# A change to a kernel

A Trainium2 kernel in Tile for eight cores. Each change is traced through the code before it is run; then its result is given, and at the end why.

## The inputs

From the reference program:

~~~python
kernel_name = 'mk_decoder_postln_d1_seqx_r4_db32fb'
~~~

The reference program's inputs, by name, type and shape, before any split over the cores:

~~~text
x: bfloat16 [8, 256, 256]
ctx_1024: bfloat16 [8, 120, 256]
L0_attn_Wq: bfloat16 [256, 1024]
L0_attn_Wk: bfloat16 [256, 1024]
L0_attn_Wv: bfloat16 [256, 1024]
L0_attn_Wo: bfloat16 [1024, 256]
L0_attn_bo: bfloat16 [256]
L0_xattn_Wq: bfloat16 [256, 256]
L0_xattn_Wk: bfloat16 [256, 256]
L0_xattn_Wv: bfloat16 [256, 256]
L0_xattn_gru_wih: bfloat16 [768, 256]
L0_xattn_gru_whh: bfloat16 [768, 256]
L0_xattn_gru_bih: bfloat16 [768]
L0_xattn_gru_bhh: bfloat16 [768]
L0_xattn_slot_norm_w: bfloat16 [256]
L0_xattn_input_norm_w: bfloat16 [256]
L0_ffn_gate_w: bfloat16 [256, 8]
L0_ffn_gate_b: bfloat16 [8]
L0_ffn_sh_w1: bfloat16 [256, 1024]
L0_ffn_sh_b1: bfloat16 [1024]
L0_ffn_sh_w2: bfloat16 [1024, 256]
L0_ffn_sh_b2: bfloat16 [256]
L0_ffn_ew1: bfloat16 [8, 256, 1024]
L0_ffn_eb1: bfloat16 [8, 1024]
L0_ffn_ew2: bfloat16 [8, 1024, 256]
L0_ffn_eb2: bfloat16 [8, 256]
~~~

## The kernel

This version passes the check below.

~~~python
import numpy as np
import ml_dtypes
import concourse.bass as bass
import concourse.tile as tile
from concourse import mybir
from concourse.libnrt import PhysicalAddress, get_dma_mask_from_physical, logical_to_physical_core_id
BF = mybir.dt.bfloat16
F32 = mybir.dt.float32
ACT = mybir.ActivationFunctionType
ALU = mybir.AluOpType
AX = mybir.AxisListType
B8 = ("core_a", "core_b", "hbm")
def input_shard_spec():
    return {"x": (B8, None, None), "ctx_1024": (B8, None, None)}
def _consts():
    c = np.zeros((128, 1290), np.float32)
    c[:, 0:128] = np.eye(128)
    i = np.arange(128)
    c[:, 128:256] = np.where(i[None, :] > (i % 64)[:, None], -1e9, 0.0)
    c[:, 264:392] = i[None, :] == (i % 64)[:, None]
    c[:, 392:520] = i[None, :] == (i % 64)[:, None] + 64
    c[:, 256:264] = -1.0 * ((i[:, None] % 64) == np.arange(8)[None, :])
    c[:, 520:648] = 1.0 / 256
    hi = np.float32(ml_dtypes.bfloat16(1e-6))
    lo = np.float32(ml_dtypes.bfloat16(np.float32(1e-6) - hi))
    c[:, 1289] = 1.0 + i
    c[120, 1288] = hi
    c[121, 1288] = lo
    c[:, 1032:1160] = np.eye(128) - 1.0 / 256
    c[:, 1160:1288] = -1.0 / 256
    c[:, 776:904] = i[:, None] <= i[None, :]
    c[:, 904:1032] = 1.0 + i[None, :]
    c[:, 648:776] = 2.0 * np.eye(128)
    return c.astype(ml_dtypes.bfloat16)
def kernel(tc, ins, outs):
    nc = tc.nc
    out = outs[0]
    V, S, T, G, SY = nc.vector, nc.scalar, nc.tensor, nc.gpsimd, nc.sync
    PE, EACT, EDVE, EPOOL = mybir.EngineType.PE, mybir.EngineType.Activation, mybir.EngineType.DVE, mybir.EngineType.Pool
    LNEXP = "natural_log_exp_and_others"
    EXPT = "exp_and_others"
    ARS = "abs_reciprocal_sqrt_and_small"
    GELU = "gelu_apprx_tanh_and_others"
    with (
        tc.sbuf_pool(name="w", bufs=1) as wp,
        tc.sbuf_pool(name="t", bufs=1) as tp,
        tc.sbuf_pool(name="r", bufs=2) as rp,
        tc.psum_pool(name="ps", bufs=8) as pp,
        tc.tile_pool(name="dram", bufs=1, space=bass.MemoryType.DRAM) as dp,
    ):
        at_pool = tc.sbuf_pool(name="at", bufs=1)
        ap = at_pool.__enter__()
        def bank(dt=F32):
            return pp.tile([128, 512] if dt == F32 else [128, 1024], dt, tag="bank", name="bank")
        xT = wp.tile([128, 2, 256], BF, name="xT")
        SY.dma_start_transpose(out=xT[:], in_=ins["x"][0])
        wq = ap.tile([128, 2, 1024], BF, name="wq")
        wk = ap.tile([128, 2, 1024], BF, name="wk")
        wv = ap.tile([128, 2, 1024], BF, name="wv")
        def kxn(name):
            return ins[name][:, :].rearrange("(c p) n -> p c n", p=128)
        S.dma_start(out=wq[:, :, 0:256], in_=kxn("L0_attn_Wq")[:, :, 0:256])
        S.dma_start(out=wk[:, :, 0:256], in_=kxn("L0_attn_Wk")[:, :, 0:256])
        S.dma_start(out=wv[:, :, 0:512], in_=kxn("L0_attn_Wv")[:, :, 0:512])
        ctab = nc.inline_tensor(_consts(), name="ctab")
        cst = wp.tile([128, 1288], BF, name="cst")
        SY.dma_start(out=cst[:, 0:520], in_=ctab[:, 0:520])
        ident = cst[:, 0:128]
        maskS = cst[:, 128:256]
        sel8 = cst[:, 256:264]
        idA, idB = cst[:, 264:392], cst[:, 392:520]
        mean1 = cst[:, 520:648]
        ident2 = cst[:, 648:776]
        upper = cst[:, 776:904]
        iota1 = cst[:, 904:1032]
        identC, negM = cst[:, 1032:1160], cst[:, 1160:1288]
        S.preload_act_table_set(LNEXP)
        zero_w = wp.tile([128, 256], BF, name="zero_w")
        V.memset(zero_w[:], 0.0)
        eps = wp.tile([128, 2], F32, name="eps")
        V.memset(eps[:, 0:1], 1e-5)
        V.memset(eps[:, 1:2], 1e-6)
        epsL, epsR = eps[:, 0:1], eps[:, 1:2]
        def rsqrt(o, i, e, scale=1.0):
            S.activation(o, i, ACT.Abs_reciprocal_sqrt, bias=e, scale=scale)
        def wtile(name, rows, cols):
            return wp.tile([128, rows // 128, cols], BF, name=name.replace("L0_", ""))
        for g in range(1, 4):
            cs = slice(g * 256, (g + 1) * 256)
            SY.dma_start(out=wq[:, :, cs], in_=kxn("L0_attn_Wq")[:, :, cs])
            SY.dma_start(out=wk[:, :, cs], in_=kxn("L0_attn_Wk")[:, :, cs])
            if g == 1:
                SY.dma_start(out=cst[:, 520:1288], in_=ctab[:, 520:1288])
        ctx = wp.tile([128, 256], BF, name="ctx")
        SY.dma_start(out=ctx[0:120, :], in_=ins["ctx_1024"][0])
        bcol = wp.tile([128, 2, 2], BF, name="bcol")
        xb = ap.tile([128, 2, 256], BF, name="xb")
        with nc.allow_non_contiguous_dma(reason="small per-partition vectors"):
            SY.dma_start(out=bcol[:, 0, :], in_=ins["L0_attn_bo"][:].rearrange("(c p) -> p c", p=128))
            SY.dma_start(out=bcol[:, 1, :], in_=ins["L0_ffn_sh_b2"][:].rearrange("(c p) -> p c", p=128))
        bcf = wp.tile([128, 2, 2], F32, name="bcf")
        def load(name, rows, cols):
            t = wtile(name, rows, cols)
            SY.dma_start(out=t[:], in_=kxn(name))
            return t
        wo = load("L0_attn_Wo", 1024, 256)
        woT = ap.tile([128, 2, 1024], BF, name="woT")
        SY.dma_start_transpose(out=woT[:], in_=ins["L0_attn_Wo"][:, :])
        SY.dma_start(out=wv[:, :, 512:1024], in_=kxn("L0_attn_Wv")[:, :, 512:1024])
        xwq = load("L0_xattn_Wq", 256, 256)
        xwk = load("L0_xattn_Wk", 256, 256)
        wvT = wp.tile([128, 2, 256], BF, name="wvT")
        wihT = wp.tile([128, 2, 768], BF, name="wihT")
        whhTs = [wp.tile([128, 2, 768], BF, name=f"whhT{i}") for i in range(3)]
        for dst, name in ((wvT, "L0_xattn_Wv"), (wihT, "L0_xattn_gru_wih"), (whhTs[0], "L0_xattn_gru_whh")):
            SY.dma_start_transpose(out=dst[:], in_=ins[name][:, :])
        ones_f = wp.tile([128, 256], BF, name="ones_f")
        V.memset(ones_f[:], 1.0)
        pads = wp.tile([128, 264], BF, name="pads")
        V.memset(pads[:], 0.0)
        bhn_p, gb_p = pads[:, 0:256], pads[:, 256:264]
        mts = []
        for g in range(4):
            m = wp.tile([128, 2, 128], BF, name=f"m{g}")
            G.memset(m[:], 0.0)
            mts.append(m)
        v_sb = ap.tile([128, 2, 16, 65], BF, name="v_sb")
        G.memset(v_sb[:, :, :, 64:65], 1.0)
        norms = wp.tile([128, 2, 2], BF, name="norms")
        rz_b = wp.tile([128, 1], BF, name="rz_b")
        slot_b = wp.tile([128, 1], BF, name="slot_b")
        slot = wp.tile([128, 1], F32, name="slot")
        VW = wp.tile([128, 768], BF, name="VW")
        G.memset(VW[96:128, :], 0.0)
        with nc.allow_non_contiguous_dma(reason="small per-partition vectors"):
            SY.dma_start(out=norms[:, 0, :], in_=ins["L0_xattn_slot_norm_w"][:].rearrange("(c p) -> p c", p=128))
            SY.dma_start(out=norms[:, 1, :], in_=ins["L0_xattn_input_norm_w"][:].rearrange("(c p) -> p c", p=128))
            SY.dma_start(out=rz_b[:], in_=ctab[:, 1288:1289])
            SY.dma_start(out=slot_b[:], in_=ctab[:, 1289:1290])
        SY.dma_start(out=VW[120:121, :], in_=ins["L0_xattn_gru_bih"][None, :])
        SY.dma_start(out=VW[121:122, 0:512], in_=ins["L0_xattn_gru_bhh"][None, 0:512])
        SY.dma_start(out=bhn_p[0:1, :], in_=ins["L0_xattn_gru_bhh"][None, 512:768])
        b1raw = wp.tile([128, 128], BF, name="b1raw")
        SY.dma_start(out=b1raw[0:64, :], in_=ins["L0_ffn_eb1"][:, :].rearrange("e (c p) -> (e c) p", p=128))
        SY.dma_start(out=b1raw[64:72, :], in_=ins["L0_ffn_sh_b1"][:].rearrange("(c p) -> c p", p=128))
        gw = wp.tile([128, 2, 8], BF, name="gw")
        SY.dma_start(out=gw[:], in_=ins["L0_ffn_gate_w"][:, :].rearrange("(c p) e -> p c e", p=128))
        SY.dma_start(out=gb_p[0:1, :], in_=ins["L0_ffn_gate_b"][None, :])
        w1s, w2s = [], []
        for e in range(9):
            a = wp.tile([128, 2, 1024], BF, name=f"w1_{e}")
            b = wp.tile([128, 8, 256], BF, name=f"w2_{e}")
            sa = ins["L0_ffn_sh_w1"][:, :] if e == 0 else ins["L0_ffn_ew1"][e - 1]
            sb = ins["L0_ffn_sh_w2"][:, :] if e == 0 else ins["L0_ffn_ew2"][e - 1]
            SY.dma_start(out=a[:], in_=sa.rearrange("(c p) n -> p c n", p=128))
            SY.dma_start(out=b[:], in_=sb.rearrange("(c p) n -> p c n", p=128))
            w1s.append(a)
            w2s.append(b)
            if e == 0:
                b2b = wp.tile([128, 8, 256], BF, name="b2b")
                SY.dma_start(out=b2b[:], in_=ins["L0_ffn_eb2"][:, :].unsqueeze(0).to_broadcast([128, 8, 256]))
        attn_t = wp.tile([128, 256], BF, name="attn_t")
        G.memset(attn_t[96:128, :], 1.0)
        e_t = wp.tile([128, 256], BF, name="e_t")
        G.memset(e_t[96:128, :], 1.0)
        qT = ap.tile([128, 8, 256], BF, name="qT")
        kT = ap.tile([128, 8, 256], BF, name="kT")
        attnT = wp.tile([128, 8, 256], BF, name="attnT")
        EO = (slice(0, 64), slice(64, 128))
        st = [dict() for _ in range(4)]
        def xpose():
            dm0 = bank()
            for _ in range(13):
                T.matmul(dm0[:, 0:256], zero_w[:, 0:128], zero_w[:], start=True, stop=True)
        def QK(g):
            for w, dst, cp in ((wq, qT, S.copy), (wk, kT, S.copy if g else V.tensor_copy)):
                ps = bank()
                for u in range(2):
                    hp = 2 * g + u
                    for c in range(2):
                        T.matmul(ps[:, u * 256:(u + 1) * 256], w[:, c, hp * 128:(hp + 1) * 128], xT[:, c, :], start=(c == 0), stop=(c == 1))
                cp(dst[:, 2 * g:2 * g + 2, :].rearrange("p c t -> p (c t)"), ps[:])
        def Vp(i):
            hf, t = divmod(i, 2)
            ps = bank()
            for c in range(2):
                T.matmul(ps[:], xT[:, c, t * 128:(t + 1) * 128], wv[:, c, hf * 512:(hf + 1) * 512], start=(c == 0), stop=(c == 1))
            (V.tensor_copy if i == 3 else S.copy)(v_sb[:, t, hf * 8:(hf + 1) * 8, 0:64], ps[:].rearrange("p (h d) -> p h d", h=8))
        def mask(g):
            st[g]["S"] = [(bank(), bank()) for _ in range(2)]
            for ic in range(2):
                n = 128 * (ic + 1)
                o3 = [st[g]["S"][ic][eo][:, 0:2 * n].rearrange("p (h j) -> p h j", h=2) for eo in range(2)]
                for eo in range(2):
                    T.matmul(o3[eo][:, :, n - 128:n], idA[EO[eo], :], maskS[EO[eo], :].unsqueeze(1).to_broadcast([64, 2, 128]), start=True, stop=False, skip_group_check=True)
                for eo in range(2):
                    T.matmul(o3[eo][:, :, n - 64:n], idB[EO[eo], :], maskS[EO[eo], 0:64].unsqueeze(1).to_broadcast([64, 2, 64]), start=False, stop=False, skip_group_check=True)
        def scores(g):
            for ic in range(2):
                n = 128 * (ic + 1)
                bks = st[g]["S"][ic]
                for u in range(2):
                    for eo in range(2):
                        T.matmul(bks[eo][:, u * n:(u + 1) * n], qT[EO[eo], 2 * g + u, ic * 128:(ic + 1) * 128], kT[EO[eo], 2 * g + u, 0:n], start=False, stop=True, skip_group_check=True)
        def red(g):
            for ic in range(2):
                n = 128 * (ic + 1)
                bks = st[g]["S"][ic]
                for eo in range(2):
                    V.tensor_reduce(mts[g][:, ic, eo * 64 + 2 * g:eo * 64 + 2 * g + 2], bks[eo][:, 0:2 * n].rearrange("p (h j) -> p h j", h=2), AX.X, ALU.max)
        def mtr(g):
            pm = bank(BF)
            for ic in range(2):
                T.transpose(pm[:, ic * 128:(ic + 1) * 128], mts[g][:, ic, :], ident)
            st[g]["mT"] = mT = rp.tile([128, 256], BF, name="mT")
            V.tensor_copy(mT[:], pm[:, 0:256])
        def exps(g):
            mT = st[g]["mT"]
            st[g]["PT"] = []
            for jc in range(2):
                n = 256 - 128 * jc
                bks = (bank(), bank())
                for u in range(2):
                    for eo in range(2):
                        T.matmul(bks[eo][:, u * n:(u + 1) * n], kT[EO[eo], 2 * g + u, jc * 128:(jc + 1) * 128], qT[EO[eo], 2 * g + u, 256 - n:256], start=True, stop=False)
                    for eo in range(2):
                        T.matmul(bks[eo][:, u * n:(u + 1) * n], sel8[EO[eo], 2 * g + u:2 * g + u + 1].to_broadcast([64, 128]), mT[EO[eo], 256 - n:256], start=False, stop=True)
                row = []
                for eo in range(2):
                    p = ap.tile([128, 2, n], BF, name=f"PT{jc}{eo}_{g}")
                    S.activation(p[:].rearrange("p h i -> p (h i)"), bks[eo][:, 0:2 * n], ACT.Exp, scale=0.125)
                    G.affine_select(p[:, :, 0:128], p[:, :, 0:128], pattern=[[0, 2], [1, 128]], compare_op=ALU.is_ge, fill=0.0, base=0, channel_multiplier=-1)
                    row.append(p)
                st[g]["PT"].append(row)
        def av(g):
            PT = st[g]["PT"]
            st[g]["an"] = an = rp.tile([128, 2, 256], BF, name="an")
            pos = (bank(), bank())
            for ic in range(2):
                po = pos[ic]
                for u in range(2):
                    for eo in range(2):
                        hh = 2 * u + eo
                        o = po[:, hh * 65:(hh + 1) * 65]
                        T.matmul(o, PT[0][eo][:, u, ic * 128:(ic + 1) * 128], v_sb[:, 0, 4 * g + hh, :], start=True, stop=(ic == 0))
                        if ic == 1:
                            T.matmul(o, PT[1][eo][:, u, :], v_sb[:, 1, 4 * g + hh, :], start=False, stop=True)
            st[g]["po"] = pos
        def avn(g):
            an, pos, rss = st[g]["an"], st[g]["po"], []
            for ic in range(2):
                rs = rp.tile([128, 4, 1], F32, name=f"rs{ic}")
                V.reciprocal(rs[:], pos[ic][:, 0:260].rearrange("p (h d) -> p h d", h=4)[:, :, 64:65])
                rss.append(rs)
            for ic in range(2):
                p3 = pos[ic][:, 0:260].rearrange("p (h d) -> p h d", h=4)
                V.tensor_tensor(an[:, ic, :].rearrange("p (h d) -> p h d", h=4), p3[:, :, 0:64], rss[ic][:].to_broadcast([128, 4, 64]), ALU.mult)
        def atr(g):
            an = st[g]["an"]
            pa = bank(BF)
            pa2 = bank(BF) if g == 3 else pa[:, 256:512]
            for u in range(2):
                for ic in range(2):
                    T.transpose((pa, pa2)[u][:, ic * 128:(ic + 1) * 128], an[:, ic, u * 128:(u + 1) * 128], ident)
            if g == 3:
                S.copy(attnT[:, 6, :], pa[:, 0:256])
                V.tensor_copy(attnT[:, 7, :], pa2[:, 0:256])
            else:
                S.copy(attnT[:, 2 * g:2 * g + 2, :].rearrange("p c t -> p (c t)"), pa[:, 0:512])
        pnT = tp.tile([128, 2, 120], BF, name="pnT")
        g_sb = tp.tile([128, 2, 256], BF, name="g_sb")
        A = wp.tile([128, 2, 128], BF, name="A")
        vpT = tp.tile([128, 2, 120], BF, name="vpT")
        b1 = wp.tile([128, 72], F32, name="b1")
        pn = tp.tile([128, 256], BF, name="pn")
        norm0 = tp.tile([128, 2], F32, name="norm0")
        def pre_pn():
            V.tensor_scalar(pn[0:120, :], ctx[0:120, :], cms[0:120, :], None, ALU.mult)
        cms = tp.tile([128, 1], F32, name="cms")
        def pre_ctx():
            csq = tp.tile([128, 256], F32, name="csq")
            S.activation(csq[0:120, :], ctx[0:120, :], ACT.Square, accum_out=cms[0:120, :])
            S.activation(cms[0:120, :], cms[0:120, :], ACT.Ln, bias=epsR[0:120, :], scale=1.0 / 256)
            S.activation(cms[0:120, :], cms[0:120, :], ACT.Exp, scale=-0.5)
        def pre_ctx2():
            pb = bank(BF)
            for c in range(2):
                T.transpose(pb[:, c * 128:c * 128 + 120], pn[0:120, c * 128:(c + 1) * 128], ident[0:120, 0:120])
            V.tensor_copy(norm0[:], norms[:, 0, :])
            for c in range(2):
                V.tensor_scalar(pnT[:, c, :], pb[:, c * 128:c * 128 + 120], norms[:, 1, c:c + 1], None, ALU.mult)
        def pre_G():
            pg = bank()
            for jc in range(2):
                for oc in range(2):
                    T.matmul(pg[:, jc * 256:(jc + 1) * 256], xwk[:, oc, jc * 128:(jc + 1) * 128], xwq[:, oc, :], start=(oc == 0), stop=(oc == 1))
            st[0]["pg"] = pg
        def pre_G2():
            V.tensor_copy(g_sb[:].rearrange("p c t -> p (c t)"), st[0]["pg"][:])
        def pre_A():
            st[1]["pA"] = pA = bank()
            for oc in range(2):
                for jc in range(2):
                    T.matmul(pA[:, 256 + oc * 128:256 + oc * 128 + 120], wvT[:, jc, oc * 128:(oc + 1) * 128], pnT[:, jc, :], start=(jc == 0), stop=(jc == 1))
            for c in range(2):
                for jc in range(2):
                    T.matmul(pA[:, c * 128:c * 128 + 120], g_sb[:, jc, c * 128:(c + 1) * 128], pnT[:, jc, :], start=(jc == 0), stop=(jc == 1))
        def pre_A2():
            pA = st[1]["pA"]
            V.tensor_copy(vpT[:], pA[:, 256:512].rearrange("p (c m) -> p c m", c=2)[:, :, 0:120])
            for c in range(2):
                V.tensor_scalar(A[:, c, 0:120], pA[:, c * 128:c * 128 + 120], norm0[:, c:c + 1], None, ALU.mult)
        def pre_whh0():
            G.tensor_scalar(whhTs[0][:, :, 512:768], whhTs[0][:, :, 512:768], 0.5, 0.0, ALU.mult, ALU.add)
        def pre_whh():
            for i in (1, 2):
                G.tensor_scalar(whhTs[i][:], whhTs[0][:], 0.5 ** i, 0.0, ALU.mult, ALU.add)
        def pre_VW(px, lo, hi, start):
            for oc in range(2):
                T.matmul(px, vpT[:, oc, :], wihT[:, oc, lo:hi], start=(start and oc == 0), stop=(oc == 1), skip_group_check=True)
        def pre_b1():
            px = bank(BF)
            T.transpose(px[:, 0:72], b1raw[0:72, :], ident[0:72, 0:72])
            return px
        wsum = tp.tile([128, 8], F32, name="wsum")
        def wmean():
            pw = bank()
            for hp in range(8):
                for c in range(2):
                    T.matmul(pw[:, hp:hp + 1], woT[:, c, hp * 128:(hp + 1) * 128], negM[:, 0:1], start=(c == 0), stop=(c == 1))
            st[0]["pw"] = pw
        def wmean2():
            V.tensor_copy(wsum[:], st[0]["pw"][:, 0:8])
        def center(hps, act=(), eng=V):
            for hp in act:
                S.activation(wo[:, hp, :], wo[:, hp, :], ACT.Identity, bias=wsum[:, hp:hp + 1])
            for hp in hps:
                eng.tensor_scalar(wo[:, hp, :], wo[:, hp, :], wsum[:, hp:hp + 1], 0.0, ALU.add, ALU.add)
        py = []
        def wo_part(hps, init=False):
            if init:
                py.extend((bank(), bank()))
            for c in range(2):
                o = py[c][:, 0:256]
                cs = slice(c * 128, (c + 1) * 128)
                if init:
                    for k in range(2):
                        T.matmul(o, identC if k == c else negM, xb[:, k, :], start=(k == 0), stop=False)
                for hp in hps:
                    T.matmul(o, wo[:, hp, cs], attnT[:, hp, :], start=False, stop=(hp == 7))
        def spin0(n):
            if n:
                dm = bank()
            for _ in range(n):
                T.matmul(dm[:, 0:256], zero_w[:, 0:128], zero_w[:], start=True, stop=True)
        with tc.manual_schedule(engines={PE, EACT, EDVE, EPOOL}):
            xpose()
            G.tensor_copy(bcf[:], bcol[:])
            for c in range(2):
                G.tensor_scalar(xb[:, c, :], xT[:, c, :], bcf[:, 0, c:c + 1], 0.0, ALU.add, ALU.add)
            QK(0)
            Vp(0)
            mask(0)
            scores(0)
            red(0)
            QK(1)
            Vp(1)
            QK(2)
            mtr(0)
            mask(1)
            scores(1)
            red(1)
            pre_ctx()
            exps(0)
            QK(3)
            pre_pn()
            mtr(1)
            mask(2)
            scores(2)
            red(2)
            exps(1)
            wmean()
            wmean2()
            center((0,))
            av(0)
            mtr(2)
            mask(3)
            scores(3)
            avn(0)
            red(3)
            center((), (1, 2))
            exps(2)
            av(1)
            Vp(2)
            mtr(3)
            avn(1)
            Vp(3)
            exps(3)
            center((3, 4))
            atr(0)
            pre_ctx2()
            pre_G()
            center((5,))
            center((6, 7), eng=G)
            atr(1)
            S.preload_act_table_set(ARS)
            av(2)
            wo_part((), True)
            av(3)
            avn(2)
            avn(3)
            pre_G2()
            wo_part(range(2))
            pre_whh0()
            pre_whh()
            atr(2)
            wo_part((2, 3))
            atr(3)
            wo_part((4, 5))
            wo_part((6, 7))
            sq = tp.tile([128, 2, 256], BF, name="sq")
            pst = bank()
            for c in range(2):
                S.activation(sq[:, c, :], py[c][:, 0:256], ACT.Square)
            V.tensor_scalar(bhn_p[0:1, :], bhn_p[0:1, :], 0.5, None, ALU.mult)
            V.tensor_copy(slot[:], slot_b[:])
            pre_A()
            pre_A2()
            for c in range(2):
                T.matmul(pst[:, 0:256], mean1, sq[:, c, :], start=(c == 0), stop=(c == 1))
            pb1 = pre_b1()
            rstd = tp.tile([128, 256], F32, name="rstd")
            rsqrt(rstd[:], pst[:, 0:256], epsL)
            x1 = wp.tile([128, 2, 256], F32, name="x1")
            x1b = wp.tile([128, 2, 256], BF, name="x1b")
            def byc(x, c):
                return x[:].rearrange("p t (u k) -> p t u k", u=2)[:, :, c, :]
            def tok2(x):
                return x.rearrange("p (t k) -> p t k", t=2)
            for c in range(2):
                V.tensor_tensor(byc(x1b, c), tok2(py[c][:, 0:256]), tok2(rstd[:]), ALU.mult)
            dmb = bank()
            def spin(n):
                for _ in range(n):
                    T.matmul(dmb[:, 0:256], zero_w[:, 0:128], zero_w[:], start=True, stop=True)
            h, hb = x1, x1b
            for it in range(3):
                k = 0.5 ** it
                last = it == 2
                pr, XH0, XH1, R0, R1, Z, psn = (bank() for _ in range(7))
                lo, hi = slice(0, 256), slice(256, 512)
                XH, R, Zs = (XH0, XH1), (R0[:, lo], R1[:, lo]), (Z[:, lo], Z[:, hi])
                HN = (XH0[:, hi], XH1[:, hi])
                pss = psn[:, 2:4]
                U = (slice(0, 128), slice(128, 256))
                for t in range(2):
                    for u in range(2):
                        T.matmul(HN[t][:, U[u]], bhn_p[:, U[u]], ones_f[:, 0:128], start=(u == 0), stop=False, skip_group_check=True)
                if it == 0:
                    pre_VW(dmb[0:120, :], 0, 512, True)
                    pre_VW(psn[0:120, hi], 512, 768, True)
                    S.copy(VW[0:120, 0:512], dmb[0:120, :])
                    S.copy(VW[0:120, 512:768], psn[0:120, hi])
                def gh(o, base, c, starts=(False, False), stop=False, us=(0, 1)):
                    for u in us:
                        for t in range(2):
                            T.matmul(o[t][:, U[u]], whhTs[it][:, c, base + u * 128:base + (u + 1) * 128], hb[:, t, U[c]], start=(starts[t] and c == 0 and u == 0), stop=stop, skip_group_check=True)
                if it == 0:
                    V.tensor_copy(b1[:], pb1[:, 0:72])
                    sq = tp.tile([128, 2, 256], BF, name="ssq")
                    for t in range(2):
                        V.tensor_tensor(sq[:, t, :], hb[:, t, :], hb[:, t, :], ALU.mult)
                T.matmul(pr[0:120, 0:256], A[:, 0, 0:120], byc(hb, 0), start=True, stop=False, skip_group_check=True)
                T.matmul(pr[0:120, 0:256], A[:, 1, 0:120], byc(hb, 1), start=False, stop=True, skip_group_check=True)
                gh(HN, 512, 0, us=(0,))
                for t in range(2):
                    for u in range(2):
                        T.matmul(pss[:, t:t + 1], sq[:, t, U[u]], mean1[:, 0:1], start=(t == 0 and u == 0), stop=(u == 1), skip_group_check=True)
                gh(HN, 512, 0, us=(1,))
                prs = tp.tile([128, 256], F32, name="prs")
                V.tensor_copy(prs[0:120, :], pr[0:120, lo])
                if it == 0:
                    for c in range(2):
                        V.tensor_tensor(byc(x1, c), tok2(py[c][:, 0:256]), tok2(rstd[:]), ALU.mult)
                    x1l = tp.tile([128, 2, 256], BF, name="x1l")
                    G.tensor_tensor(x1l[:], x1[:], x1b[:], ALU.subtract)
                gh(HN, 512, 1, stop=True)
                if it:
                    gh(R, 0, 0, (True, True), us=(0,))
                rrb = tp.tile([128, 2], BF, name="rrb")
                with nc.allow_low_precision(reason="bf16 matmul weights"):
                    rsqrt(rrb[:], pss, epsR, k * k)
                S.preload_act_table_set(EXPT)
                for t in range(2):
                    T.matmul(psn[0:120, 256 + t * 128:384 + t * 128], rrb[:, t:t + 1].to_broadcast([128, 120]), ident, start=False, stop=(t == 1), skip_group_check=True)
                gh(R, 0, 0, (it == 0, it == 0), us=(1,) if it else (0, 1))
                gh(R, 0, 1)
                for c in range(2):
                    gh(Zs, 256, c, (True, False))
                spin(4)
                sc = tp.tile([128, 256], F32, name="sc")
                mx = tp.tile([128, 1], F32, name="mx")
                V.tensor_tensor_reduce(sc[0:120, :], prs[0:120, :], psn[0:120, hi], k / 16, -3.0e38, ALU.mult, ALU.max, mx[0:120, :])
                nmx = tp.tile([128, 1], F32, name="nmx")
                V.tensor_scalar(nmx[0:120, :], mx[0:120, :], -1.0, None, ALU.mult)
                HNs = tp.tile([128, 2, 256], BF, name="HNs")
                for t in range(2):
                    V.tensor_copy(HNs[:, t, :], HN[t])
                zs = tp.tile([128, 1], F32, name="zs")
                S.activation(e_t[0:120, :], sc[0:120, :], ACT.Exp, bias=nmx[0:120, :], accum_out=zs[0:120, :])
                rz = tp.tile([128, 1], F32, name="rz")
                rs = tp.tile([128, 2], BF, name="rsq")
                e2 = tp.tile([128, 256], BF, name="e2")
                with nc.allow_low_precision(reason="bf16 matmul weights"):
                    V.reciprocal(rz_b[0:120, :], zs[0:120, :])
                    V.reciprocal(rz[0:120, :], zs[0:120, :])
                    V.tensor_scalar(e2[0:120, :], e_t[0:120, :], rz[0:120, :], None, ALU.mult)
                    for t in range(2):
                        T.matmul(psn[:, t:t + 1], e_t[0:122, t * 128:(t + 1) * 128], rz_b[0:122, 0:1], start=True, stop=True)
                    V.reciprocal(rs[:], psn[:, 0:2])
                for t in range(2):
                    T.matmul(XH[t][:, lo], ident, HNs[:, t, :], start=False, stop=False, skip_group_check=True)
                rsb = (psn[0:120, hi][:, U[0]], pr[0:120, U[0]])
                for t in range(2):
                    T.matmul(rsb[t], rs[:, t:t + 1].to_broadcast([128, 120]), ident, start=True, stop=True)
                for t in range(2):
                    V.tensor_tensor(attn_t[0:120, U[t]], e2[0:120, U[t]], rsb[t], ALU.mult)
                if last:
                    Y = (R0[:, hi], R1[:, hi])
                    for src in (x1b, x1l):
                        for t in range(2):
                            T.matmul(Y[t], ident, src[:, t, :], start=False, stop=False, skip_group_check=True)
                else:
                    spin(3)
                def vw(o, t, base):
                    for u in range(2):
                        T.matmul(o[:, U[u]], VW[0:122, base + u * 128:base + (u + 1) * 128], attn_t[0:122, U[t]], start=False, stop=(base < 512), skip_group_check=True)
                tr = tp.tile([128, 2, 256], BF, name="tr")
                tz = tp.tile([128, 2, 256], BF, name="tz")
                trb = tp.tile([128, 2, 256], BF, name="trb")
                nn = tp.tile([128, 2, 256], BF, name="nn")
                omz = tp.tile([128, 2, 256], BF, name="omz")
                zh = tp.tile([128, 2, 256], F32, name="zh")
                vw(R[0], 0, 0)
                vw(XH0[:, lo], 0, 512)
                vw(R[1], 1, 0)
                for t in range(2):
                    S.activation(tr[:, t, :], R[t], ACT.Tanh, scale=0.5)
                for t in range(2):
                    vw(Zs[t], t, 256)
                for t in range(2):
                    S.activation(tz[:, t, :], Zs[t], ACT.Tanh, scale=0.5)
                vw(XH1[:, lo], 1, 512)
                for t in range(2):
                    V.tensor_tensor(trb[:, t, :], tr[:, t, :], HNs[:, t, :], ALU.mult)
                spin(2)
                for t in range(2):
                    spin(1)
                    T.matmul(XH[t][:, lo], ident, trb[:, t, :], start=False, stop=True, skip_group_check=True)
                if last:
                    for t in range(2):
                        T.matmul(Y[t], ident, h8[:, t, :], start=False, stop=False, skip_group_check=True)
                else:
                    spin(2)
                for u in range(2):
                    S.activation(nn[:, u, :], XH[u][:, lo], ACT.Tanh)
                S.preload_act_table_set(ARS)
                g = 0.125 if last else 1.0
                with nc.allow_low_precision(reason="bf16 state update terms"):
                    if last:
                        zt = tp.tile([128, 2, 256], BF, name="zt")
                        for t in range(2):
                            V.tensor_scalar(omz[:, t, :], tz[:, t, :], -g / k, g / k, ALU.mult, ALU.add)
                            V.tensor_tensor(zt[:, t, :], tz[:, t, :], h8[:, t, :], ALU.mult)
                        for t in range(2):
                            V.tensor_tensor(nn[:, t, :], nn[:, t, :], omz[:, t, :], ALU.mult)
                        for t in range(2):
                            T.matmul(Y[t], ident, zt[:, t, :], start=False, stop=False, skip_group_check=True)
                        for t in range(2):
                            T.matmul(Y[t], ident, nn[:, t, :], start=False, stop=False, skip_group_check=True)
                    else:
                        zhb = tp.tile([128, 2, 256], BF, name="zhb")
                        zp = tp.tile([128, 2, 256], BF, name="zp")
                        G.tensor_scalar(zp[:, 1, :], tz[:, 1, :], 1.0, 1.0, ALU.mult, ALU.add)
                        G.tensor_tensor(zhb[:, 1, :], zp[:, 1, :], hb[:, 1, :], ALU.mult)
                        V.tensor_scalar(zp[:, 0, :], tz[:, 0, :], 1.0, 1.0, ALU.mult, ALU.add)
                        V.tensor_scalar(omz[:, 0, :], tz[:, 0, :], -1.0 / k, 1.0 / k, ALU.mult, ALU.add)
                        V.tensor_tensor(zhb[:, 0, :], zp[:, 0, :], hb[:, 0, :], ALU.mult)
                        V.tensor_scalar(omz[:, 1, :], tz[:, 1, :], -1.0 / k, 1.0 / k, ALU.mult, ALU.add)
                        for u in range(2):
                            V.tensor_tensor(nn[:, u, :], nn[:, u, :], omz[:, u, :], ALU.mult)
                        h2 = wp.tile([128, 2, 256], F32, name=f"h{it}")
                        hb2 = wp.tile([128, 2, 256], BF, name=f"hb{it}")
                        sq = tp.tile([128, 2, 256], BF, name="ssq")
                        for u in range(2):
                            V.tensor_tensor(hb2[:, u, :], nn[:, u, :], zhb[:, u, :], ALU.add)
                            V.tensor_tensor(sq[:, u, :], hb2[:, u, :], hb2[:, u, :], ALU.mult)
                        for u in range(2):
                            G.tensor_tensor(zh[:, u, :], zp[:, u, :], h[:, u, :], ALU.mult)
                            G.tensor_tensor(h2[:, u, :], nn[:, u, :], zh[:, u, :], ALU.add)
                        h, hb = h2, hb2
                        if it == 1:
                            h8 = tp.tile([128, 2, 256], BF, name="h8")
                            G.tensor_scalar(h8[:], h[:], 0.125, 0.0, ALU.mult, ALU.add)
            yb = tp.tile([128, 2, 256], BF, name="yb")
            sq = tp.tile([128, 2, 256], BF, name="sq")
            mu2 = tp.tile([128, 2], F32, name="mu2")
            var = tp.tile([128, 2], F32, name="var")
            rsb = tp.tile([128, 2], BF, name="rsb")
            rsp = (Z[:, U[0]], XH0[:, U[0]])
            spin(4)
            for t in range(2):
                V.tensor_copy(yb[:, t, :], Y[t])
            S.activation(sq[:, 0, :], yb[:, 0, :], ACT.Square)
            V.tensor_tensor(sq[:, 1, :], yb[:, 1, :], yb[:, 1, :], ALU.mult)
            for t in range(2):
                for u in range(2):
                    T.matmul(pr[:, 4 + t:5 + t], yb[:, t, U[u]], mean1[:, 0:1], start=(t == 0 and u == 0), stop=(u == 1), skip_group_check=True)
            def centre(t):
                for c in range(2):
                    T.matmul(Y[t].rearrange("p (u k) -> p u k", u=2), negM, yb[:, t, U[c]].unsqueeze(1).to_broadcast([128, 2, 128]), start=False, stop=(c == 1), skip_group_check=True)
            centre(0)
            for t in (1, 0):
                for u in range(2):
                    T.matmul(psn[:, 6 + t:7 + t], sq[:, t, U[u]], mean1[:, 0:1], start=(t == 1 and u == 0), stop=(u == 1), skip_group_check=True)
            centre(1)
            spin(6)
            S.activation(mu2[:], pr[:, 4:6], ACT.Square)
            xc = tp.tile([128, 2, 256], F32, name="xc")
            V.tensor_copy(xc[:, 0, :], Y[0])
            V.tensor_tensor(var[:], psn[:, 6:8], mu2[:], ALU.subtract)
            V.tensor_copy(xc[:, 1, :], Y[1])
            with nc.allow_low_precision(reason="bf16 matmul weights"):
                rsqrt(rsb[:], var[:], epsL)
            S.preload_act_table_set(GELU)
            for t in range(2):
                T.matmul(rsp[t], rsb[:, t:t + 1].to_broadcast([128, 128]), ident, start=True, stop=True)
            x2 = wp.tile([128, 2, 256], F32, name="x2")
            x2b = wp.tile([128, 2, 256], BF, name="x2b")
            x2c = wp.tile([128, 2, 256], BF, name="x2c")
            x2l = wp.tile([128, 2, 256], BF, name="x2l")
            for dst in (x2b, x2):
                for t in range(2):
                    V.tensor_tensor(dst[:, :, U[t]], xc[:, t, :].rearrange("p (u k) -> p u k", u=2), rsp[t].unsqueeze(1).to_broadcast([128, 2, 128]), ALU.mult)
            for c in range(2):
                G.tensor_scalar(x2c[:, c, :], x2[:, c, :], 2.0, bcf[:, 1, c:c + 1], ALU.mult, ALU.add)
            for t in range(2):
                V.tensor_tensor(x2l[:, :, U[t]], x2[:, :, U[t]], x2b[:, :, U[t]], ALU.subtract)
        at_pool.__exit__(None, None, None)
        fp_pool = tc.sbuf_pool(name="ff", bufs=1)
        fp = fp_pool.__enter__()
        f2_pool = tc.sbuf_pool(name="f2", bufs=2)
        f2 = f2_pool.__enter__()
        lg = fp.tile([128, 2, 8], F32, name="lg")
        top = fp.tile([128, 2, 8], F32, name="top")
        hm = fp.tile([128, 2], F32, name="hm")
        th = fp.tile([128, 2, 8], F32, name="th")
        den = fp.tile([128, 2, 8], F32, name="den")
        zt = fp.tile([128, 2], F32, name="zt")
        s12 = fp.tile([128, 2], F32, name="s12")
        wgt = fp.tile([128, 2, 8], F32, name="wgt")
        mask = fp.tile([128, 2, 8], BF, name="mask")
        posm = fp.tile([128, 2, 8], F32, name="posm")
        pos2 = fp.tile([128, 2, 8], F32, name="pos2")
        pmx = fp.tile([128, 1], BF, name="pmx")
        ovf = fp.tile([128, 1], F32, name="ovf")
        ovi = fp.tile([128, 1], mybir.dt.int32, name="ovi")
        selw = fp.tile([128, 8, 2, 128], BF, name="selw")
        x2t = fp.tile([128, 2, 256], BF, name="x2t")
        hS = fp.tile([128, 8, 256], BF, name="hS")
        sel = fp.tile([128, 8, 2, 128], BF, name="sel")
        selT = fp.tile([128, 8, 256], BF, name="selT")
        rows = [dp.tile([16, 128], BF, name=f"rows{i}") for i in range(2)]
        rowb = [fp.tile([128, 2, 8], BF, name=f"rowb{i}") for i in range(2)]
        bc = [fp.tile([128, 16, 128], BF, name=f"bc{i}") for i in range(2)]
        mine = fp.tile([128, 2, 256], BF, name="mine")
        every = fp.tile([128, 2, 8, 256], BF, name="every")
        G.memset(every[:].rearrange("p t r d -> p (t r d)"), 0.0)
        acc = (bank(), bank())
        est = {}
        def tokmaj():
            pt = bank(BF)
            for t in range(2):
                for c in range(2):
                    T.transpose(pt[:, t * 256 + c * 128:t * 256 + c * 128 + 128], x2b[:, c, t * 128:(t + 1) * 128], ident)
            V.tensor_copy(x2t[:].rearrange("p t d -> p (t d)"), pt[:, 0:512])
        def sh1(i2):
            ps = bank()
            for n in ((0, 128), (128, 256)) if i2 == 0 else ((0, 256),):
                for u in range(2):
                    ic = 2 * i2 + u
                    for c in range(2):
                        T.matmul(ps[:, u * 256 + n[0]:u * 256 + n[1]], w1s[0][:, c, ic * 128:(ic + 1) * 128], x2b[:, c, n[0]:n[1]], start=(c == 0), stop=(c == 1))
            for u in range(2):
                ic = 2 * i2 + u
                S.activation(hS[:, ic, :], ps[:, u * 256:(u + 1) * 256], ACT.Gelu_apprx_tanh, bias=b1[:, 64 + ic:65 + ic])
        def logits():
            pl = bank()
            for t in range(2):
                o = pl[:, t * 8:(t + 1) * 8]
                ts_ = slice(t * 128, (t + 1) * 128)
                T.matmul(o, ones_f[:, 0:128], gb_p, start=True, stop=False)
                for c in range(2):
                    T.matmul(o, x2b[:, c, ts_], gw[:, c, :], start=False, stop=False)
                for c in range(2):
                    T.matmul(o, x2l[:, c, ts_], gw[:, c, :], start=False, stop=(c == 1))
            V.tensor_copy(lg[:].rearrange("p t e -> p (t e)"), pl[:, 0:16])
            for t in range(2):
                V.max(top[:, t, :], lg[:, t, :])
            V.tensor_tensor(mask[:], lg[:], top[:, :, 1:2].to_broadcast([128, 2, 8]), ALU.is_ge)
        def gates():
            for t in range(2):
                V.tensor_scalar(hm[:, t:t + 1], top[:, t, 0:1], -0.5, None, ALU.mult)
                S.activation(th[:, t, :], lg[:, t, :], ACT.Tanh, bias=hm[:, t:t + 1], scale=0.5)
        def positions():
            pc = bank()
            T.matmul(pc[:, 0:8], upper, mask[:, 0, :], start=True, stop=True)
            T.matmul(pc[:, 8:16], ones_f[:, 0:128], mask[:, 0, :], start=True, stop=False)
            T.matmul(pc[:, 8:16], upper, mask[:, 1, :], start=False, stop=True)
            V.tensor_tensor(posm[:], pc[:, 0:16].rearrange("p (t e) -> p t e", t=2), mask[:], ALU.mult)
        def select(e, src, dst, eng=V):
            for t in range(2):
                eng.tensor_scalar(dst[:, t, :], iota1, src[:, t, e:e + 1], 1.0, ALU.is_equal, ALU.mult)
        def selectw(e, src, eng=V):
            for t in range(2):
                eng.tensor_scalar(selw[:, e, t, :], iota1, src[:, t, e:e + 1], wgt[:, t, e:e + 1], ALU.is_equal, ALU.mult)
        def weights():
            V.tensor_scalar(den[:], th[:], -1.0, 1.0, ALU.mult, ALU.add)
            V.reciprocal(den[:], den[:])
            V.scalar_tensor_tensor(th[:], th[:], 1.0, den[:], ALU.add, ALU.mult)
            V.tensor_reduce(zt[:], th[:], AX.X, ALU.add)
            V.tensor_tensor(den[:], mask[:], th[:], ALU.mult)
            V.tensor_reduce(s12[:], den[:], AX.X, ALU.add)
            V.scalar_tensor_tensor(s12[:], zt[:], 1e-9, s12[:], ALU.mult, ALU.add)
            V.reciprocal(s12[:], s12[:])
            V.tensor_tensor(wgt[:], den[:], s12[:].unsqueeze(2).to_broadcast([128, 2, 8]), ALU.mult)
        def overflow():
            px = bank(BF)
            with nc.allow_low_precision(reason="integers up to 256"):
                V.tensor_reduce(pmx[:], posm[:], AX.XY, ALU.max)
            T.transpose(px[0:1, 0:128], pmx[:], ident)
            V.tensor_reduce(ovf[0:1, :], px[0:1, 0:128], AX.X, ALU.max)
            V.tensor_copy(ovi[0:1, :], ovf[0:1, :])
        def base():
            for t in range(2):
                ts_ = slice(t * 128, (t + 1) * 128)
                for c in range(2):
                    cs = slice(c * 128, (c + 1) * 128)
                    T.matmul(acc[t][:, cs], x2c[:, c, ts_], ident, start=False, stop=False, skip_group_check=True)
        def sh2(ics, first=False, ts=(0, 1)):
            for t in ts:
                for ic in ics:
                    T.matmul(acc[t][:, 0:256], hS[:, ic, t * 128:(t + 1) * 128], w2s[0][:, ic, :], start=(first and ic == ics[0]), stop=False, skip_group_check=True)
        def spread(i, src):
            V.tensor_copy(rowb[i][:], src[:])
            with nc.allow_non_contiguous_dma(reason="small table"):
                SY.dma_start(out=rows[i][:].rearrange("q p -> p q"), in_=rowb[i][:].rearrange("p t e -> p (t e)"))
            SY.dma_start(out=bc[i][:], in_=rows[i][:].unsqueeze(0).to_broadcast([128, 16, 128]))
        def selTd(e):
            of = [b[:].rearrange("p (t e) k -> p t e k", t=2)[:, :, e, :] for b in bc]
            V.scalar_tensor_tensor(selT[:, e, :].rearrange("p (t k) -> p t k", t=2), of[0], slot[:], of[1], ALU.is_equal, ALU.mult)
        def selTs(es, src, dst, copy=V.tensor_copy):
            px = bank(BF)
            n = len(es)
            for i, e in enumerate(es):
                for t in range(2):
                    T.transpose(px[:, i * 256 + t * 128:i * 256 + t * 128 + 128], src(e)[:, t, :], ident)
            copy(dst, px[:, 0:n * 256])
        def gather(e, se, copy=V.tensor_copy):
            px = bank()
            for c in range(2):
                for t in range(2):
                    T.matmul(px[:, c * 128:(c + 1) * 128], x2t[:, t, c * 128:(c + 1) * 128], se[:, t, :], start=(t == 0), stop=(t == 1))
            xe = f2.tile([128, 2, 128], BF, name="xe")
            copy(xe[:].rearrange("p c s -> p (c s)"), px[:, 0:256])
            est[e] = dict(xe=xe)
        def gemm1(e):
            xe = est[e]["xe"]
            est[e]["h"] = h_ = f2.tile([128, 8, 128], BF, name="hE")
            for q in range(2):
                ps = bank()
                for j in range(4):
                    ic = 4 * q + j
                    for c in range(2):
                        T.matmul(ps[:, j * 128:(j + 1) * 128], w1s[e + 1][:, c, ic * 128:(ic + 1) * 128], xe[:, c, :], start=(c == 0), stop=(c == 1))
                for j in range(4):
                    ic = 4 * q + j
                    S.activation(h_[:, ic, :], ps[:, j * 128:(j + 1) * 128], ACT.Gelu_apprx_tanh, bias=b1[:, 8 * e + ic:8 * e + ic + 1])
        def gemm2(e, n=256, second=False):
            h_ = est[e]["h"]
            est[e]["Y"] = Y = f2.tile([128, 256], BF, name="Y2") if second else fp.tile([128, 256], BF, name=f"Y{e}")
            for i in range(256 // n):
                cs = slice(i * n, (i + 1) * n)
                p2 = bank()
                for ic in range(8):
                    T.matmul(p2[:, 0:n], h_[:, ic, :], w2s[e + 1][:, ic, cs], start=(ic == 0), stop=(ic == 7))
                if second:
                    S.copy(Y[:, cs], p2[:, 0:n])
                    G.tensor_tensor(Y[:, cs], Y[:, cs], b2b[:, e, cs], ALU.add)
                else:
                    V.tensor_tensor(Y[:, cs], p2[:, 0:n], b2b[:, e, cs], ALU.add)
        def combine(e, sT, last, ts=(0, 1)):
            for t in ts:
                T.matmul(acc[t][:, 0:256], sT[:, t * 128:(t + 1) * 128], est[e]["Y"][:], start=False, stop=last, skip_group_check=True)
        with tc.manual_schedule(engines={PE, EACT}):
            sh1(0)
            sh1(1)
            tokmaj()
            logits()
            gates()
            sh1(2)
            sh1(3)
            positions()
            spread(0, posm)
            sh2((0, 1), True)
            base()
            select(0, posm, sel[:, 0])
            select(1, posm, sel[:, 1])
            gather(0, sel[:, 0])
            sh2((2, 3))
            gather(1, sel[:, 1])
            gemm1(0)
            sh2((4, 5), ts=(0,))
            weights()
            spread(1, wgt)
            select(2, posm, sel[:, 2])
            for e in range(1, 8):
                gemm1(e)
                if e < 7:
                    gather(e + 1, sel[:, e + 1])
                gemm2(e - 1)
                if e < 6:
                    select(e + 2, posm, sel[:, e + 2])
                if e == 3:
                    overflow()
                if e > 3:
                    selTd(e - 4)
                    combine(e - 4, selT[:, e - 4], False, ts=(0,))
            S.preload_act_table_set(ARS)
            for e in range(4, 8):
                selTd(e)
                if e < 6:
                    combine(e, selT[:, e], False, ts=(0,))
            combine(0, selT[:, 0], False, ts=(1,))
        with tc.manual_schedule(engines={PE, EACT, EDVE}):
            gemm2(7, 128)
            combine(6, selT[:, 6], False, ts=(0,))
            sh2((6, 7), ts=(0,))
            ov = nc.values_load(ovi[0:1, 0:1], engines=[PE, EACT, EPOOL], min_val=0, max_val=256)
            for e in (1, 2):
                combine(e, selT[:, e], False, ts=(1,))
            combine(7, selT[:, 7], True, ts=(0,))
            sh2((4, 5, 6, 7), ts=(1,))
            for e in range(3, 8):
                combine(e, selT[:, e], e == 7, ts=(1,))
            mv = f2.tile([128, 2, 2], F32, name="mv")
            for t in range(2):
                st6 = f2.tile([128, 6], F32, name="st6")
                V.bn_stats(st6[:], acc[t][:, 0:256])
                V.bn_aggr(mv[:, t, :], st6[:])
                rsqrt(mv[:, t, 1:2], mv[:, t, 1:2], epsL)
                V.scalar_tensor_tensor(mine[:, t, :], acc[t][:, 0:256], mv[:, t, 0:1], mv[:, t, 1:2].to_broadcast([128, 256]), ALU.subtract, ALU.mult)
        with tc.If(ov > 128):
            G.tensor_scalar(pos2[:], posm[:], 1.0, -128.0, ALU.mult, ALU.add)
            for e in range(8):
                select(e, pos2, sel[:, e], G)
                selectw(e, pos2, G)
            for e in range(8):
                gather(e, sel[:, e], S.copy)
                selTs([e], lambda e: selw[:, e], selT[:, e, :], S.copy)
                gemm1(e)
                gemm2(e, second=True)
                combine(e, selT[:, e], e == 7)
            fst = fp.tile([128, 2, 4], F32, name="fst")
            fsc = fp.tile([128, 2, 256], F32, name="fsc")
            for t in range(2):
                m_, v_, b_, q_ = (fst[:, t, i:i + 1] for i in range(4))
                S.activation(fsc[:, t, :], acc[t][:, 0:256], ACT.Identity, accum_out=m_)
                S.activation(fsc[:, t, :], acc[t][:, 0:256], ACT.Square, accum_out=v_)
                G.tensor_scalar(m_, m_, 1.0 / 256, 0.0, ALU.mult, ALU.add)
                G.tensor_scalar(v_, v_, 1.0 / 256, 0.0, ALU.mult, ALU.add)
                G.tensor_tensor(q_, m_, m_, ALU.mult)
                G.tensor_tensor(v_, v_, q_, ALU.subtract)
                rsqrt(v_, v_, epsL)
                G.tensor_tensor(b_, m_, v_, ALU.mult)
                G.tensor_scalar(b_, b_, -1.0, 0.0, ALU.mult, ALU.add)
                S.activation(fsc[:, t, :], acc[t][:, 0:256], ACT.Identity, bias=b_, scale=v_)
                G.tensor_copy(mine[:, t, :], fsc[:, t, :])
        parts = [(t, slice(64 * h_, 64 * h_ + 64)) for t in range(2) for h_ in range(2)]
        with tc.collective(replica_groups=[list(range(8))], shared_outs=[every[:]], sems=4) as cc:
            for arm in tc.SwitchCoreId([EPOOL], n=128):
                r = arm.logical % 8
                chip = [logical_to_physical_core_id(arm.logical - r + i, arm.node_id_4) for i in range(8)]
                root = PhysicalAddress.from_phys(chip[0], node_id=arm.node_id_4)
                mask_of = [get_dma_mask_from_physical(c, chip[0]) for c in chip]
                if r:
                    for i, (t, ps_) in enumerate(parts):
                        cc.remote_dma(every[ps_, t, r, :], mine[ps_, t, :], remote_sem=cc.sems[i], pid=root.pnc, routing_id=root.rid, dma_engine_mask=mask_of[r])
                else:
                    cc.wait_entry_barrier(synchronizes=[every[:]])
                    for i, (t, ps_) in enumerate(parts):
                        cc.wait_inc(cc.sems[i], sum(m.bit_count() for m in mask_of[1:]), acquire=[every[ps_, t, :, :]])
        with tc.manual_schedule(engines={EACT, mybir.EngineType.SP}):
          for i, (t, ps_) in enumerate(parts):
            if i == 2:
                SY.dma_start(out=out[0].rearrange("(t p) d -> p t d", p=128), in_=mine[:])
            eng = (SY, S, S, SY)[i]
            eng.dma_start(out=out[1:8, t * 128 + ps_.start:t * 128 + ps_.stop, :].rearrange("r p d -> p r d"), in_=every[ps_, t, 1:8, :])
        f2_pool.__exit__(None, None, None)
        fp_pool.__exit__(None, None, None)
~~~

## The check

Each version is built for the chip and then run in the instruction-level simulator with its race detector on. The run must end, and the outputs must be finite and agree with the reference within bounds. A version can fail by a data race, a semaphore race, a deadlock, NaN or inf, wrong values, a read of memory that it has not written, or a refusal by the build. The simulator fills memory that was never written with NaN and refuses most reads of bytes that still belong to an earlier tile. Tile gives a tile its slot at its first write; tiles of one tag take their slots in the order in which the code first writes them, while other ready work may be reordered; a deadlock over slots is found when the kernel is built.

## Change 1, to the kernel above

~~~diff
--- before.py
+++ after.py
@@ -581,8 +581,8 @@
                     else:
                         zhb = tp.tile([128, 2, 256], BF, name="zhb")
                         zp = tp.tile([128, 2, 256], BF, name="zp")
+                        G.scalar_tensor_tensor(zhb[:, 1, :], tz[:, 1, :], 1.0, hb[:, 1, :], ALU.add, ALU.mult)
                         G.tensor_scalar(zp[:, 1, :], tz[:, 1, :], 1.0, 1.0, ALU.mult, ALU.add)
-                        G.tensor_tensor(zhb[:, 1, :], zp[:, 1, :], hb[:, 1, :], ALU.mult)
                         V.tensor_scalar(zp[:, 0, :], tz[:, 0, :], 1.0, 1.0, ALU.mult, ALU.add)
                         V.tensor_scalar(omz[:, 0, :], tz[:, 0, :], -1.0 / k, 1.0 / k, ALU.mult, ALU.add)
                         V.tensor_tensor(zhb[:, 0, :], zp[:, 0, :], hb[:, 0, :], ALU.mult)
@@ -594,14 +594,17 @@
                         sq = tp.tile([128, 2, 256], BF, name="ssq")
                         for u in range(2):
                             V.tensor_tensor(hb2[:, u, :], nn[:, u, :], zhb[:, u, :], ALU.add)
+                        for u in range(2):
                             V.tensor_tensor(sq[:, u, :], hb2[:, u, :], hb2[:, u, :], ALU.mult)
                         for u in range(2):
                             G.tensor_tensor(zh[:, u, :], zp[:, u, :], h[:, u, :], ALU.mult)
                             G.tensor_tensor(h2[:, u, :], nn[:, u, :], zh[:, u, :], ALU.add)
                         h, hb = h2, hb2
                         if it == 1:
+                            every = wp.tile([128, 2, 8, 256], BF, name="every")
                             h8 = tp.tile([128, 2, 256], BF, name="h8")
                             G.tensor_scalar(h8[:], h[:], 0.125, 0.0, ALU.mult, ALU.add)
+                            G.memset(every[:].rearrange("p t r d -> p (t r d)"), 0.0)
             yb = tp.tile([128, 2, 256], BF, name="yb")
             sq = tp.tile([128, 2, 256], BF, name="sq")
             mu2 = tp.tile([128, 2], F32, name="mu2")
@@ -674,8 +677,6 @@
         rowb = [fp.tile([128, 2, 8], BF, name=f"rowb{i}") for i in range(2)]
         bc = [fp.tile([128, 16, 128], BF, name=f"bc{i}") for i in range(2)]
         mine = fp.tile([128, 2, 256], BF, name="mine")
-        every = fp.tile([128, 2, 8, 256], BF, name="every")
-        G.memset(every[:].rearrange("p t r d -> p (t r d)"), 0.0)
         acc = (bank(), bank())
         est = {}
         def tokmaj():
~~~

### Trace

1. Hunks in order.
 - GRU update: `G.scalar_tensor_tensor(zhb[:, 1, :], tz[:, 1, :], 1.0, hb[:, 1, :], ALU.add, ALU.mult)` replaces the `G.tensor_tensor` that read `zp[:, 1, :]`, and now precedes the `zp[:, 1, :]` write.
 - The `hb2`/`sq` loop is split into two loops on V.
 - `every` (tag `every`, [128, 2, 8, 256] BF) becomes a `wp` tile made at `it == 1`, and its G memset follows `h8`.
 - The old `fp` tile and memset are removed.
 - No PSUM bank or explicit semaphore is touched.

2. Arithmetic of the new instruction. The passing call `V.scalar_tensor_tensor(th[:], th[:], 1.0, den[:], ALU.add, ALU.mult)` fixes the argument order: (in0 op0 scalar) op1 in1. The new line therefore gives (tz + 1) * hb. The old pair rounded tz + 1 to bf16 in `zp` and then multiplied. The new one omits that intermediate rounding and has the same shape, [128, 256]. Values stay within rounding of the old ones.

3. Is the operand set legal on G? `tz`, `hb` and `zhb` are all SBUF tiles at partition 0, so the Trainium skill's PSUM page, which bars GpSimd from PSUM, is satisfied. All three are bf16 with unit step. The kernel uses `scalar_tensor_tensor` only on V elsewhere; on G it uses `tensor_scalar` and `tensor_tensor`. The Trainium skill does not say whether GpSimd accepts this opcode. This stays an open build risk, with no printed line that refuses it.

4. Reads in the new order. At `it=0`, `tz[:, 1, :]` comes from the S Tanh and `hb` is `x1b`, written whole by the V loop over c through `byc`. At `it=1`, `hb` is `hb0`, with both halves written in the first trip. `zp[:, 1, :]` is no longer needed by `zhb`; its later reader is `zh[:, 1, :] = zp * h` on G, still after the write. Tile records the edges from S and V to G, so nothing is read unwritten.

5. Slots for `zhb` and `zp`, one each. At `it=1`, the first `zhb` write needs the `it=0` V adds finished, and those precede it through the state chain. `zp` at `it=1` needs `zh` of `it=0` finished on G, which is earlier in G's queue. Swapping the two writes affects separate tags. No cycle arises.

6. Could the split V loop starve something? The order becomes hb2[0], hb2[1], sq[0], sq[1]. hb2[1] needs `zhb[:, 1]`, which G makes from `tz` without needing any of these V results. The `ssq` slot was last read by the `pss` matmuls of the same trip, already issued on PE before this point. sq[0] is merely later, and its readers come in the next trip. Progress is preserved.

7. Space during attention, in bytes per partition. `every` is 2*8*256*2 = 8192. `wp` is about 127,330 before and 135,520 after; the nine w1/w2 pairs alone are 73,728. `tp` is about 25,920 and `rp` 3,200. `at` is 12,288 + 1,024 + 4,096 + 4,160 + 8,192 + 12,288 = 42,048. The total is about 206,690, against roughly 208 KiB = 212,992. The margin is about 6.2 KiB, so attention fits.

8. Space in the FFN phase. `fp` loses the 8192 that `wp` gains, so with `f2` at 6,272 and `fp` near 33,540 the total stays about 204,450. The tighter phase is attention, closed in step 7.

9. Who reads the moved buffer? The name `every` is bound in trip `it == 1`, which always runs, and no later line rebinds it. At `it == 2` the name is untouched. The memset covers all 4096 elements. Readers and writers are `cc.remote_dma(every[ps_, t, r, :], ...)`, the acquires and the final DMAs.

10. Can a peer's write arrive before the local memset? The root runs `cc.wait_entry_barrier(synchronizes=[every[:]])`, and `shared_outs=[every[:]]` names the same tile. The memset is now earlier in G's order, still before the collective, and a tracked writer of that tile. The `wp` slot has no earlier owner and is not reused. Naming the tile in `shared_outs` covers the ordering.

11. Does the long memset harm the last trip? It follows `h8` on G, so `h8`'s readers on PE and V depend only on the earlier instruction. The next G work is `x2c` after the loop, reached in order. No wait runs backward.

12. Weighing. Ordering, slots, values and space hold. The riskiest new access is the peers' DMA into the relocated `every`, closed by the entry barrier. The residual doubt is G accepting `scalar_tensor_tensor`, which would be a build refusal. On the printed lines the forecast is a pass, with moderate confidence.

Verdict before the run: it passes the check (chance of passing: 57 in 100).

### Result

The version was refused by the build.

~~~text
ValueError: I-911: Engine Pool is invalid for TensorScalarPtr instruction. Must be DVE. A scalar_tensor_tensor runs only on the Vector engine (DVE), and the compiler refuses the program. Use nc.vector.scalar_tensor_tensor
~~~

## Trying a fix

Steps 3 and 12 named this risk and left it open. The message settles it: the build refuses I-911, a TensorScalarPtr on Engine Pool, and the only scalar_tensor_tensor on G is the new line that makes `zhb[:, 1, :]`. The repair needs that product from instructions Pool accepts, as the old pair did through `zp`.

~~~diff
--- before.py
+++ after.py
@@ -582,6 +582,6 @@
                         zhb = tp.tile([128, 2, 256], BF, name="zhb")
                         zp = tp.tile([128, 2, 256], BF, name="zp")
-                        G.scalar_tensor_tensor(zhb[:, 1, :], tz[:, 1, :], 1.0, hb[:, 1, :], ALU.add, ALU.mult)
                         G.tensor_scalar(zp[:, 1, :], tz[:, 1, :], 1.0, 1.0, ALU.mult, ALU.add)
+                        G.tensor_tensor(zhb[:, 1, :], zp[:, 1, :], hb[:, 1, :], ALU.mult)
                         V.tensor_scalar(zp[:, 0, :], tz[:, 0, :], 1.0, 1.0, ALU.mult, ALU.add)
                         V.tensor_scalar(omz[:, 0, :], tz[:, 0, :], -1.0 / k, 1.0 / k, ALU.mult, ALU.add)
~~~

The restored pair is the one that built and passed before, so I-911 should go, and `zp[:, 1, :]` is again written before it is read. The split V loop and the early memset stay. The remaining risk is space: `every` adds 8192 bytes to `wp` while `at` is live, and the trace's margin of about 6.2 KiB is estimated. An overflow there could have been hidden by the first refusal. Chance of passing: 77 in 100.

The patched version passed the check.

The run confirms that putting the pair on Pool back in place of the one new instruction cures the refusal, and that the split V loop and the early memset of `every` pass with it; the patched version was not run on a chip. Against the first kernel the patch adds no order: its two lines stand as they do there. It gives up the fused form, which would have left out the bf16 rounding of tz + 1 and made `zhb[:, 1, :]` without waiting for `zp[:, 1, :]`. No other printed line needs this mend.

## Why change 1 failed

The rule that decides the case is that `scalar_tensor_tensor` runs only on the Vector engine, and it comes from the build's message. Shapes, dtypes, memories and order play no part. Before the change these lines were protected because G received only `tensor_scalar` and `tensor_tensor` here, and every `scalar_tensor_tensor` in the kernel was on V.

On a chip. The build refuses this version, so no program exists and nothing reaches a chip.

The trace in hindsight. Step 3 reached the deciding line and left it open: "This stays an open build risk, with no printed line that refuses it." Step 12 then forecast a pass, so absence of a written rule was weighed as permission. The printed code gave a strong hint, not proof: every other `scalar_tensor_tensor` is on V (`weights`, `selTd`, the `mine` normalisation), while G receives only `memset`, `tensor_copy`, `tensor_scalar`, `tensor_tensor` and `affine_select`. Even inside the `tc.If(ov > 128)` block, where elementwise work is put on G, it stays within `tensor_scalar`, `tensor_tensor` and `tensor_copy`.

Step 7's `at` sum holds: the six terms add to 42,048. The `wp` and `tp` totals were given without their terms, but a recount of the printed tiles, each padded to a multiple of 32 bytes, gives them. The conclusion that the tiles fit is supported by the patched version, which keeps `every` in `wp` and passes.

To carry over. When a change moves or adds an instruction on the Pool engine, check that exact opcode against that engine, and treat `scalar_tensor_tensor` as Vector-only, as the message states. That a kernel uses an opcode on one engine only does not prove that the other refuses it, but where no rule is found it is a reason to lower the chance of a pass.
